# A change to a kernel

A Trainium2 kernel in raw Bass. Each change is traced through the code before it is run; then its result is given, and at the end why.

## The inputs

From the reference program:

~~~python
kernel_name = 'mk_macaron_d1_jaxref_r8_b293f8'
~~~

The reference program's inputs, by name, type and shape:

~~~text
L0_attn_x: float32 [2, 2048, 128]
L0_attn_rope_cos: float32 [508, 4]
L0_attn_rope_sin: float32 [508, 4]
L0_attn_wq: float32 [128, 128]
L0_attn_wk: float32 [128, 128]
L0_attn_wv: float32 [128, 128]
L0_attn_wo: float32 [128, 128]
L0_attn_q_norm_w: float32 [8]
L0_attn_k_norm_w: float32 [8]
L0_ffn_gate_w: float32 [8, 128]
L0_ffn_w_gate: float32 [8, 128, 176]
L0_ffn_w_up: float32 [8, 128, 176]
L0_ffn_w_down: float32 [8, 176, 128]
L0_ffn_sw_gate: float32 [128, 176]
L0_ffn_sw_up: float32 [128, 176]
L0_ffn_sw_down: float32 [176, 128]
L0_ffn_shared_gate_w: float32 [1, 128]
~~~

## The kernel

This version passes the check below. Parts that the changes do not touch are left out, as marked.

~~~python
from contextlib import ExitStack
import concourse.bass as bass
from concourse import mybir
# ... lines 4 to 9 stand in the diff
P = 128
D = 128
BATCH, SEQ = 2, 2048
T = BATCH * SEQ
NT = T // P
BLK = 512
NB = T // BLK
TPB = BLK // P
BPS = SEQ // BLK
E = 8
I = 176
R = (E + 1) * I
CH = -(-R // P)
TAIL = R - (CH - 1) * P
TAIL_UP = P // 2
assert 0 < TAIL <= TAIL_UP and E * I <= (CH - 1) * P
HEADS, HD = 16, 8
HD1 = HD + 1
BH = BATCH * HEADS
PATCH = 508
KT = SEQ // P
LN_EPS, RMS_EPS = 1e-5, 1e-6
BUFS = 3
# ... lines 33 to 35 left out
PRIME = 1
W_PIECE = 208
PAIRS = [(0, 0), (0, 1), (0, 2), (1, 0), (1, 1), (2, 0)]
# ... lines 39 to 44 left out
HI, LO = 0, 1
PASSES = [(HI, HI), (HI, LO), (LO, HI)]
def flat(a):
    return a[:] if len(a.shape) == 2 else a[:].rearrange("p c d -> p (c d)")
def prime(eng, *sems):
    for s in sems:
        eng.sem_inc(s, PRIME)
def build(nc, x_in, rope_cos, rope_sin, wq, wk, wv, wo, q_norm_w, k_norm_w, gate_w, w_gate, w_up,
          w_down, sw_gate, sw_up, sw_down, shared_gate_w, c_ident, c_expert_rows, c_block_rows,
          c_dim_rows, c_pair_rows, c_head_mean, c_swap, c_rank, out):
    x_dram = x_in.rearrange("b (n p) d -> p (b n) d", p=P)
    out_dram = out.rearrange("b (n p) d -> p (b n) d", p=P)
# ... lines 57 to 62 stand in the diff
        def sb(name, shape, dt=F32):
            return ctx.enter_context(nc.sbuf_tensor(name, shape, dt))
        def sem(name):
            return ctx.enter_context(nc.semaphore(name))
        ps = ctx.enter_context(nc.psum_tensor("ps", [P, 8, BLK], F32))
        x = sb("x", [P, NT, D])
        stats = sb("stats", [P, NT, 6])
        xnT = [sb("xnT" + part, [P, T], F32R) for part in ("_hi", "_lo")]
        wgate = [sb("wgate" + part, [P, CH * P], F32R) for part in ("_hi", "_lo")]
        wup = [sb("wup" + part, [P, CH * P], F32R) for part in ("_hi", "_lo")]
# ... lines 73 to 79 stand in the diff
        gateT = [sb("gateT" + part, [P, P], F32R) for part in ("_hi", "_lo")]
        wqT = [sb("wqT" + part, [P, D], F32R) for part in ("_hi", "_lo")]
        wkT = [sb("wkT" + part, [P, D], F32R) for part in ("_hi", "_lo")]
        wvT = [sb("wvT" + part, [P, D], F32R) for part in ("_hi", "_lo")]
        woT = sb("woT", [P, D])
        norm_w = sb("norm_w", [P, 2])
        rope = sb("rope", [P, 2, BLK])
        logits = sb("logits", [P, NT, E + 1])
        v = sb("v", [P, BATCH, HEADS, KT, HD])
        combT = v[0:E + 1].rearrange("p b h t d -> p (b h t d)")
        q_head = [sb(f"q_head{i}", [P, SEQ], BF16) for i in range(BUFS)]
        k_head = [sb(f"k_head{i}", [P, SEQ], BF16) for i in range(BUFS)]
        vals = [sb(f"vals{i}", [P, KT, 32]) for i in range(BUFS)]
        with ExitStack() as weights_ctx:
            raw_w = [weights_ctx.enter_context(nc.sbuf_tensor("raw_" + w, [P, CH * P], F32))
                     for w in ("wgate", "wup", "wdown")]
            w_loaded = [sem("ld_" + w) for w in ("wgate", "wup", "wdown")]
            loaded = sem("ld_loaded")
# ... lines 98 to 104 stand in the diff
            def next_kept(name, shape, dt=F32):
                return next_ctx.enter_context(nc.sbuf_tensor("nx_" + name, shape, dt))
            nxt = Next(sem, next_kept, ps, x, stats, xnT, ident)
            expert_phase(nc, sem, "e1", ps, x, xnT, wgate, wup, wdown, comb_rows[0], comb_stored, ident, q_head,
                         stats=stats, beside=nxt)
        qk_loaded = [sem(f"qk_loaded{i}") for i in range(BUFS)]
        qk_stored = [sem(f"qk_stored{i}") for i in range(3)]
        qkv_phase(nc, sem, ps, xnT, (wqT, wkT, wvT), norm_w, head_mean, swap, rope, ident, v,
                  q_rows, k_rows, q_head, k_head, qk_loaded, qk_stored)
        with ExitStack() as sums_ctx:
# ... lines 115 to 126 stand in the diff
                         q_head + k_head[:1], out_dram=out_dram, beside=late, sums_stored=sums_stored)
def load_phase(nc, sem, sb, g):
    ps, ident, raw_w = g["ps"], g["ident"], g["raw_w"]
# ... lines 130 to 135 left out
    with ExitStack() as tmp:
# ... lines 137 to 148 left out
        def _(sp):
# ... lines 150 to 164 left out
            w_loaded, loaded = g["w_loaded"], g["loaded"]
# ... lines 166 to 170 left out
            sp.dma_start(raw_w[0][:, tail_up:tail_up + TAIL], g["sw_up"][:, I - TAIL:I]).then_inc(w_loaded[0], 16)
            full = E * I // P
            assert full * P == E * I and (CH - full - 1) * P < I <= (CH - full) * P
            down = raw_w[2][:].rearrange("p (c d) -> p c d", c=CH)
            sp.dma_start(down[:, 0:full, :],
# ... lines 176 to 182 stand in the diff
            sp.wait_ge(consts, 16 * 15)
        @block.gpsimd
        def _(pool):
# ... lines 186 to 188 left out
        def _(act):
# ... lines 190 to 194 left out
        def _(pe):
            pe.wait_ge(consts, 16 * 15)
            for i in range(4):
                pe.transpose(ps[:, i, 0:D], raw[:, i, :], ident[:]).then_inc(turned, 1)
# ... lines 199 to 209 left out
        def _(dve):
# ... lines 211 to 226 left out
            small = [(g[w], ps[:, i, 0:D]) for i, w in enumerate(("wqT", "wkT", "wvT"))]
# ... lines 228 to 230 left out
            dve.tensor_copy(g["woT"][:], ps[:, 3, 0:D]).then_inc(copied, 1)
# ... lines 232 to 244 left out
def norm_phase(nc, sem, tag, ps, x, stats, xnT, ident, gateT=None, logits=None,
               weights=(), late=None):
    step = sem(tag + "_step")
# ... lines 248 to 254 left out
    scored_kept = sem(tag + "_scored_kept")
    back = sem(tag + "_back")
    kept = sem(tag + "_kept")
    TURNED, SCORED, BACK, BANKS = 0, 3, 5, 3
    NE = E + 1
# ... lines 260 to 262 left out
        total = tb("total", [P, NT])
        diff = tb("diff", [P, NT])
        within = tb("within", [P, NT])
        mean = tb("mean", [P, NT])
        between = tb("between", [P, NT])
        spread = tb("spread", [P, NT])
        var = tb("var", [P, NT])
        std = tb("std", [P, NT])
        rstd = tb("rstd", [P, NT])
        xn = tb("xn", [P, 2, TPB, D])
        scoresT = tb("scoresT", [NE, 2, BLK])
# ... lines 274 to 307 left out
            def route(b):
                pe.wait_ge(rest, b + 1)
                if b >= 2:
                    pe.wait_ge(scored_kept, b - 1)
                for n, (wp, xp) in enumerate(PASSES):
                    last = pe.matmul(ps[:, SCORED + b % 2, :], gateT[wp][:], xnT[xp][:, b * BLK:(b + 1) * BLK],
                                     start=(n == 0), stop=(n == len(PASSES) - 1))
                last.then_inc(scored, 1)
            def turn_back(b):
                pe.wait_ge(scored_kept, b + 1)
                if b >= 2:
                    pe.wait_ge(kept, b - 1)
                for j in range(TPB):
                    last = pe.transpose(ps[:, BACK + b % 2, j * NE:(j + 1) * NE], scoresT[:, b % 2, j * P:(j + 1) * P],
                                        ident[0:NE, 0:NE])
                last.then_inc(back, 1)
# ... lines 324 to 373 left out
    step = sem(tag + "_step")
    shifted = sem(tag + "_shifted")
    exped = sem(tag + "_exped")
    split = sem(tag + "_split")
    turned = sem(tag + "_turned")
    kept = [sem(f"{tag}_kept{i}") for i in range(2)]
    NE = E + 1
# ... lines 381 to 388 left out
        first = tb("first", [P, NT, E])
# ... lines 390 to 392 left out
        comb = tb("comb", [P, NT, NE])
# ... lines 394 to 457 left out
def expert_phase(nc, sem, tag, ps, x, xnT, wgate, wup, wdown, comb_rows, comb_stored, ident, room, stats=None,
# ... lines 459 to 471 left out
    rows = [P] * (CH - 1) + [TAIL]
# ... lines 473 to 480 left out
    with ExitStack() as tmp:
# ... lines 482 to 485 left out
        part = tb("part", [P, 2, BLK])
# ... lines 487 to 582 left out
        def _(dve):
# ... lines 584 to 598 left out
            for s in range(N + DOWN_AFTER + DRAIN):
# ... lines 600 to 604 left out
                if c == CH - 1 and 0 <= blk < NB:
                    dve.wait_ge(turned, blk + 1)
                    tiles = x[:, blk * TPB:(blk + 1) * TPB, :].rearrange("p n d -> p (n d)")
                    dve.scalar_tensor_tensor(tiles, ps[:, YT, :], 0.5, tiles, ALU.mult, ALU.add).then_inc(added, 1)
                blk, j = divmod(s - DOWN_AFTER - 1 - CH, CH)
                if stats is not None and j < TPB and 0 <= blk < NB:
                    if j == 0:
                        dve.wait_ge(added, blk + 1 + PRIME)
                    dve.bn_stats(stats[:, blk * TPB + j, :], x[:, blk * TPB + j, :]).then_inc(beside.counted, 1)
                beside.beside_dve(dve, s, SIDE)
        @block.sync
        def _(sp):
            def load(n):
                blk, c = divmod(n, CH)
                for a, b, expert in pieces[c]:
                    row = comb_rows[expert:expert + 1, blk * BLK:(blk + 1) * BLK]
                    sp.dma_start(cw[a:b, n % CW, :], row.broadcast_to([b - a, BLK])).then_inc(cw_loaded[n % CW], 16)
            def store(blk):
                sp.wait_ge(added, blk + 1 + PRIME)
                sp.dma_start(out_dram[:, blk * TPB:(blk + 1) * TPB, :],
                             x[:, blk * TPB:(blk + 1) * TPB, :]).then_inc(stored, 16)
# ... lines 626 to 641 stand in the diff
            if out_dram is not None:
                store(NB - 1)
            if out_dram is not None:
                sp.wait_ge(stored, 16 * NB)
def qkv_phase(nc, sem, ps, xnT, weights, norm_w, head_mean, swap, rope, ident, v, q_rows, k_rows,
              q_head, k_head, qk_loaded, stored):
    projected = sem("qk_projected")
# ... lines 649 to 654 left out
    inverted = sem("qk_inverted")
    widened = sem("qk_widened")
    spread = sem("qk_spread")
# ... lines 658 to 668 left out
    ORDER = turned_blocks + [n for n in range(NB) if n not in turned_blocks]
# ... lines 670 to 675 left out
    FACTORS = 2 * TPB * HEADS
    PARTS = 3
    with ExitStack() as tmp:
# ... lines 679 to 683 left out
        inv = tb("inv", [P, FACTORS])
# ... lines 685 to 690 left out
        def _(pe):
            def project(m):
                cols = ORDER[m] * BLK
                for i in range(2):
                    if m >= 2:
                        pe.wait_ge(normed, 2 * (m - 2) + i + 1)
                    for n, (wp, xp) in enumerate(PASSES):
                        last = pe.matmul(ps[:, QK + 2 * (m % 2) + i, :], weights[i][wp][:], xnT[xp][:, cols:cols + BLK],
                                         start=(n == 0), stop=(n == len(PASSES) - 1))
                    last.then_inc(projected, 1)
# ... lines 701 to 824 left out
        def _(pool):
# ... lines 826 to 831 left out
        def _(sp):
            for m in range(NB):
                b, n = divmod(ORDER[m], BPS)
                for i, rows in enumerate((q_rows, k_rows)):
                    sp.wait_ge(part2, 2 * m + i + 1)
                    heads = rows[b * HEADS:(b + 1) * HEADS, :, :, n * BLK:(n + 1) * BLK]
                    sp.dma_start(heads.rearrange("h d j t -> (h d) j t"), parts[:, m % PARTS, i, :, :]).then_inc(stored[m % PARTS], 16)
# ... lines 839 to 846 left out
def load_head(sp, q, k, q_rows, k_rows, loaded):
    for base in (HALF, 0):
        for part in range(3):
            first = PAIRS.index((part, 0))
            times = 3 - part
            rows = slice(base + first * HD, base + (first + times) * HD)
            same = q_rows[:, part, :].unsqueeze(0).broadcast_to([times, HD, SEQ])
# ... lines 854 to 866 stand in the diff
    CHUNKS = 2
    TILES = SEQ // P // 2
    PAIRS_OF_UNIT = 2 * TILES
    STEPS = UNITS * KT
    ENTRIES = KT * CHUNKS + 1
    LEAD = PAIRS_OF_UNIT + 12
    TURN = 9
    WEIGH_AFTER = 2
    SRING = 3
    MRING = 2
    VSTEPS = 4
    HALF_BLK = BLK // 2
    TAIL_FROM = STEPS - LEAD + 1
# ... lines 880 to 882 left out
    max_reduced = sem("at_max_reduced")
# ... lines 884 to 899 left out
    with ExitStack() as tmp:
# ... lines 901 to 907 left out
        prob = tmp.enter_context(nc.sbuf_tensor("at_prob", [P, PROBS, CHUNKS, BLK], F32))
        block = tmp.enter_context(nc.Block())
        S, M, O = 0, SRING, SRING + 2 * MRING
        @block.gpsimd
        def _(pool):
# ... lines 913 to 915 left out
            def split(u):
                i, at = u % BUFS, u * VSTEPS
# ... lines 918 to 920 left out
                pool.tensor_tensor(mparts[i][:, 0, :], neg[i][:], zero[:], ALU.add).then_inc(max_split, 1)
                pool.wait_ge(max_split, at + 1)
                pool.tensor_tensor(res[:], neg[i][:], mparts[i][:, 0, :], ALU.subtract).then_inc(max_split, 1)
                pool.wait_ge(max_split, at + 2)
                pool.tensor_tensor(mparts[i][:, 1, :], res[:], zero[:], ALU.add).then_inc(max_split, 1)
                pool.wait_ge(max_split, at + 3)
# ... lines 927 to 932 left out
            for u in range(UNITS):
                split(u)
                h, half = divmod(u, 2)
# ... lines 936 to 942 stand in the diff
                h, half = divmod(u, 2)
                sp.wait_ge(exped, turned_at(u) + 1)
                sp.dma_start(q[h % BUFS][MROW:MROW + MR, half * SEQ // 2:(half + 1) * SEQ // 2], mrows[:]).then_inc(max_placed, 16)
            def store_sums(h):
                sp.wait_ge(sums_kept, h + 1 + PRIME)
                halves = sum_rows[h].rearrange("d (a j t) -> j d a t", a=2, j=4)
                for j in range(4):
                    sp.dma_start(halves[j], sums[32 * j:32 * j + HD1, :].rearrange("d (a t) -> d a t", a=2)).then_inc(sums_stored, 16)
# ... lines 951 to 959 left out
            for h in range(BH):
# ... lines 961 to 963 left out
                if h >= 1 and h - 1 + BUFS < BH:
                    sp.wait_ge(weighed, head_done(h - 1))
# ... lines 966 to 975 stand in the diff
                if t >= PROBS:
                    act.wait_ge(weighed, t - PROBS + 1 + PRIME)
                for c in range(CHUNKS):
                    n = entry(t, c)
                    act.wait_ge(scored, n + 1)
                    act.activation(prob[:, t % PROBS, c, :], ps[:, S + n % SRING, :], ACT.Exp).then_inc(exped, 1)
            def keep_sums(h):
                act.wait_ge(weighed, head_done(h))
                act.wait_ge(sums_stored, 16 * SUM_DMAS * h + PRIME)
                act.activation(sums[:], ps[:, O, :], ACT.Copy).then_inc(sums_kept, 1)
# ... lines 986 to 1005 left out
        def _(pe):
# ... lines 1007 to 1027 left out
            def scores(t, c):
                u, g = divmod(t, KT)
                h, half = divmod(u, 2)
                n, at = entry(t, c), (2 * half + c) * BLK
# ... lines 1032 to 1054 left out
            for t in range(STEPS + WEIGH_AFTER):
                u, g = divmod(t, KT)
                for c in range(CHUNKS):
                    if t < STEPS:
                        scores(t, c)
                    if t + LEAD < STEPS:
                        maxima(t + LEAD, c)
                if t >= WEIGH_AFTER:
# ... lines 1063 to 1071 stand in the diff
                u, j = divmod(r, PAIRS_OF_UNIT)
                if j == 0 and u >= BUFS:
                    dve.wait_ge(max_found, u - BUFS + 1)
                dve.wait_ge(max_scored, r + 1)
                at = M + 2 * (r % MRING)
                dve.tensor_reduce(mx[u % BUFS][:, j // 2, j % 2:j % 2 + 1], ps[:, at:at + 2, :].rearrange("p a t -> p (a t)"),
                                  AX.X, ALU.max).then_inc(max_reduced, 1)
            def find(u):
                i = u % BUFS
                dve.wait_ge(max_reduced, (u + 1) * PAIRS_OF_UNIT)
                if u >= BUFS:
                    dve.wait_ge(max_split, (u - BUFS + 1) * VSTEPS)
                dve.tensor_reduce(neg[i][:], mx[i][:], AX.X, ALU.max, negate=True).then_inc(max_found, 1)
            for r in range(STEPS):
# ... lines 1086 to 1109 stand in the diff
        self.normed = sem("lt_normed")
        self.turned = sem("lt_turned")
# ... lines 1112 to 1119 stand in the diff
        self.exped = sem("lt_exped")
        self.split = sem("lt_split")
        self.comb_turned = sem("lt_comb_turned")
# ... lines 1123 to 1164 stand in the diff
        dve.wait_ge(self.projected, blk + 1)
        tiles = self.x[:, blk * TPB:(blk + 1) * TPB, :].rearrange("p n d -> p (n d)")
        dve.tensor_tensor(tiles, self.ps[:, bank, :], tiles, ALU.add).then_inc(self.added, 1)
# ... lines 1168 to 1200 stand in the diff
            n = blk * TPB + j
            last = dve.tensor_scalar(self.xn[:, blk % 2, j, :], self.x[:, n, :], self.small[:, 3, n:n + 1],
                                     self.small[:, 8, n:n + 1], ALU.subtract, ALU.mult)
        last.then_inc(self.normed, 1)
    def turn(self, pe, blk, bank, ring):
        pe.wait_ge(self.normed, blk + 1)
        if blk >= ring:
            pe.wait_ge(self.logits_kept, blk - ring + 1)
        for j in range(TPB):
            last = pe.transpose(self.ps[:, bank, j * P:(j + 1) * P], self.xn[:, blk % 2, j, :], self.ident[:])
        last.then_inc(self.turned, 1)
    def keep_high(self, act, blk, bank):
        act.wait_ge(self.turned, blk + 1)
        act.activation(self.xnT[HI][:, blk * BLK:(blk + 1) * BLK], self.ps[:, bank, :], ACT.Copy).then_inc(self.high, 1)
    def keep_low(self, dve, blk, bank):
        cols = slice(blk * BLK, (blk + 1) * BLK)
        dve.wait_ge(self.high, blk + 1)
# ... lines 1218 to 1245 stand in the diff
    def exps(self, act, b):
# ... lines 1247 to 1252 left out
    def route(self, dve, b, stage):
        NE, NH = E + 1, NT // BATCH
        ex, prob, key, first, both, rest = [self.wide[:, i, :, :] for i in range(6)]
        top, comb, ex9 = self.top, self.comb, self.ex9
        lg = self.logits[:, self.tiles(b), 0:E]
        rank = self.rank[:].unsqueeze(1).broadcast_to([P, NH, E])
# ... lines 1259 to 1285 left out
        elif stage == 7:
            self.then(dve, dve.tensor_tensor(both, both, first, ALU.add))
            self.then(dve, dve.tensor_tensor(top[:, 4, :], top[:, 0, :], top[:, 1, :], ALU.add))
        elif stage == 8:
            self.then(dve, dve.reciprocal(top[:, 5, :], top[:, 4, :]))
# ... lines 1291 to 1418 stand in the diff
    ROOTED = (63, 89, 114)
# ... lines 1420 to 1422 left out
    def __init__(self, sem, kept, ps, x, stats, xnT, ident):
        self.ps, self.x, self.stats, self.xnT, self.ident = ps, x, stats, xnT, ident
        self.counted = sem("nx_counted")
        self.step = sem("nx_step")
# ... lines 1427 to 1431 left out
        self.small = kept("small", [P, 9, NT])
        self.xn = kept("xn", [P, 2, TPB, D])
# ... lines 1434 to 1437 left out
    def vary(self, dve, k):
        a, b = self.GROUPS[k]
        t = slice(a * TPB, b * TPB)
        total, diff, within, mean, between, spread, var, _, _ = [self.small[:, i, t] for i in range(9)]
        even, odd = self.stats[:, t, 0:3], self.stats[:, t, 3:6]
        dve.wait_ge(self.counted, b * TPB)
        dve.tensor_tensor(total, even[:, :, 1], odd[:, :, 1], ALU.add).then_inc(self.step, 1)
        dve.tensor_tensor(diff, even[:, :, 1], odd[:, :, 1], ALU.subtract).then_inc(self.step, 1)
        dve.tensor_tensor(within, even[:, :, 2], odd[:, :, 2], ALU.add).then_inc(self.step, 1)
        dve.wait_ge(self.step, 7 * k + 3)
        dve.scalar_tensor_tensor(between, diff, 0.25, diff, ALU.mult, ALU.mult).then_inc(self.step, 1)
        dve.tensor_scalar(spread, within, 1.0 / D, LN_EPS, ALU.mult, ALU.add).then_inc(self.step, 1)
        dve.tensor_scalar(mean, total, 0.5, None, ALU.mult).then_inc(self.step, 1)
        dve.wait_ge(self.step, 7 * k + 6)
        dve.tensor_tensor(var, between, spread, ALU.add).then_inc(self.step, 1)
# ... lines 1453 to 1456 left out
    def invert(self, dve, k):
        t = slice(self.GROUPS[k][0] * TPB, self.GROUPS[k][1] * TPB)
        dve.wait_ge(self.rooted, 2 * k + 1)
        dve.reciprocal(self.small[:, 8, t], self.small[:, 7, t]).then_inc(self.rooted, 1)
        dve.wait_ge(self.rooted, 2 * k + 2)
    def normalize(self, dve, blk):
        if blk >= 2:
            dve.wait_ge(self.turned, blk - 1)
        for j in range(TPB):
            n = blk * TPB + j
            last = dve.tensor_scalar(self.xn[:, blk % 2, j, :], self.x[:, n, :], self.small[:, 3, n:n + 1],
                                     self.small[:, 8, n:n + 1], ALU.subtract, ALU.mult)
        last.then_inc(self.normed, 1)
    def turn(self, pe, blk, bank):
        pe.wait_ge(self.normed, blk + 1)
        if blk >= 1:
            pe.wait_ge(self.low, blk if blk < NB - 1 else blk - 1)
        for j in range(TPB):
            last = pe.transpose(self.ps[:, bank, j * P:(j + 1) * P], self.xn[:, blk % 2, j, :], self.ident[:])
        last.then_inc(self.turned, 1)
    def keep_high(self, act, blk, bank):
        act.wait_ge(self.turned, blk + 1)
        act.activation(self.xnT[HI][:, blk * BLK:(blk + 1) * BLK], self.ps[:, bank, :], ACT.Copy).then_inc(self.high, 1)
    def keep_low(self, dve, blk, bank):
        cols = slice(blk * BLK, (blk + 1) * BLK)
        dve.wait_ge(self.high, blk + 1)
        dve.tensor_tensor(self.xnT[LO][:, cols], self.ps[:, bank, :], self.xnT[HI][:, cols].bitcast(F32),
                          ALU.subtract).then_inc(self.low, 1)
    def beside_pe(self, pe, n, S):
        for blk in range(NB):
# ... lines 1487 to 1492 left out
        for blk in range(NB):
# ... lines 1494 to 1501 left out
        for blk in range(NB):
# ... lines 1503 to 1527 left out
        "rank": np.tile(np.arange(E, 0, -1, dtype=np.float32), (P, 1)),
# ... lines 1529 to 1547 left out
~~~

## The check

Each version is built for the chip and then run in the instruction-level simulator with its race detector on. The run must end, and the outputs must be finite and agree with the reference within bounds. A version can fail by a data race, a semaphore race, a deadlock, NaN or inf, wrong values, a read of memory that it has not written, or a refusal by the build. The simulator fills memory that was never written with NaN and refuses most reads of bytes that still belong to an earlier tile. The race detector takes semaphore waits and drains, with what follows from them, as order. Queue order serves between TensorE's matmuls and transposes, except in the row-tile case below; on another engine it does not order a compute instruction's write after an earlier compute instruction's read, whatever the distance. It also counts as data races, when nothing orders them, two engines on one PSUM bank and 32-partition quadrant, reads included; two matmuls from different row tiles of one tiling mode into one bank and quadrant; and two Pool instructions in which different Q7 cores both read or both write the same 16 partitions, the cores being counted from each operand's start partition. A wait on an engine's compute instruction covers its earlier compute instructions. Most reads of SBUF or PSUM bytes last written under another tensor's name are refused, padding included.

## Change 1, to the kernel above

~~~diff
--- before.py
+++ after.py
@@ -4,6 +4,7 @@
 F32 = mybir.dt.float32
 F32R = mybir.dt.float32r
 BF16 = mybir.dt.bfloat16
+I32 = mybir.dt.int32
 ALU = mybir.AluOpType
 ACT = mybir.ActivationFunctionType
 AX = mybir.AxisListType
@@ -57,6 +58,7 @@
     q_rows = nc.dram_tensor("q_rows", (BH, HD, 3, SEQ), BF16).ap()
     k_rows = nc.dram_tensor("k_rows", (BH, HD, 3, SEQ), BF16).ap()
     sum_rows = nc.dram_tensor("sum_rows", (BH, HD1, SEQ), F32).ap()
+    inv_rows = nc.dram_tensor("inv_rows", (BH, SEQ), F32).ap()
     comb_rows = [nc.dram_tensor("comb_rows" + tag, (E + 1, T), F32).ap() for tag in ("1", "3")]
     nc.disable_value_cache = True
     with ExitStack() as ctx:
@@ -73,7 +75,6 @@
         wdown = [sb("wdown" + part, [P, CH, D], F32R) for part in ("_hi", "_lo")]
         ident = sb("ident", [P, P])
         identb = sb("identb", [P, P], BF16)
-        block_rows = sb("block_rows", [P, NB, P])
         head_mean = sb("head_mean", [P, HEADS])
         swap = sb("swap", [P, P])
         rank = sb("rank", [P, E])
@@ -98,7 +99,7 @@
             load_phase(nc, sem, sb, locals())
             norm_phase(nc, sem, "n1", ps, x, stats, xnT, ident, gateT, logits,
                        weights=list(zip(raw_w, (wgate, wup, wdown), w_loaded, W_DMAS)),
-                       late=((loaded, 16 * 4),))
+                       late=((loaded, 16 * 3),))
         comb_stored = sem("r1_comb_stored")
         routing_phase(nc, sem, "r1", ps, logits, rank, ident, combT, comb_rows[0], comb_stored)
         with ExitStack() as next_ctx:
@@ -115,12 +116,8 @@
             def kept(name, shape, dt=F32):
                 return sums_ctx.enter_context(nc.sbuf_tensor("at_" + name, shape, dt))
             sums_stored = sem("sums_stored")
-            o_loaded = [sem(f"o_loaded{b}") for b in range(BATCH)]
-            o = kept("o", [P, BPS, BLK])
-            den = kept("den", [P, BLK])
-            inv = kept("inv", [P, BLK])
             late = Late(sem, kept, ps, x, stats, xnT, ident, gateT, logits, rank, combT, comb_rows[1], woT,
-                        block_rows, sum_rows, o, den, inv, o_loaded)
+                        sum_rows, inv_rows, sums_stored)
             attention_phase(nc, sem, kept, ps, v, identb, q_head, k_head, vals, q_rows, k_rows, qk_loaded,
                             qk_stored, sum_rows, sums_stored, late)
             expert_phase(nc, sem, "e3", ps, x, xnT, wgate, wup, wdown, comb_rows[1], late.comb_stored, ident,
@@ -176,7 +173,6 @@
                            g["w_down"].rearrange("e i h -> (e i) h").rearrange("(c p) h -> p c h", p=P)).then_inc(w_loaded[2], 16)
             sp.dma_start(down[:, full, :], g["sw_down"][0:P, :]).then_inc(w_loaded[2], 16)
             sp.dma_start(down[0:I - P, full + 1, :], g["sw_down"][P:I, :]).then_inc(w_loaded[2], 16)
-            sp.dma_start(g["block_rows"][:], g["c_block_rows"]).then_inc(loaded, 16)
             sp.dma_start(g["head_mean"][:], g["c_head_mean"]).then_inc(loaded, 16)
             sp.dma_start(g["swap"][:], g["c_swap"]).then_inc(loaded, 16)
             sp.dma_start(g["rank"][:], g["c_rank"]).then_inc(loaded, 16)
@@ -626,16 +622,14 @@
             if sums_stored is None:
                 sp.wait_ge(comb_stored, 16 * (NB // 2))
             else:
-                sp.wait_ge(comb_stored, 16)
+                sp.wait_ge(comb_stored, 16 * COMB_DMAS)
             for n in range(NB * CH):
-                if sums_stored is not None and n == 3:
-                    sp.wait_ge(sums_stored, 16 * SUM_DMAS * BH + PRIME)
-                    beside.load_sums(sp, 1)
                 if n >= CW:
                     sp.wait_ge(weighted, n - CW + 1)
-                if sums_stored is not None and n == BPS * CH:
-                    beside.store_comb(sp, 1)
-                    sp.wait_ge(comb_stored, 16 * 2)
+                if sums_stored is not None:
+                    beside.beside_sp(sp, n)
+                    if n == BPS * CH:
+                        sp.wait_ge(comb_stored, 16 * COMB_DMAS * 2)
                 load(n)
                 if out_dram is not None and n >= 2 * CH - 1 and n % CH == CH - 1:
                     store(n // CH - 1)
@@ -854,13 +848,13 @@
             sp.dma_start(q[rows, :], same).then_inc(loaded, 16)
             sp.dma_start(k[rows, :], k_rows[:, 0:times, :].rearrange("d j t -> j d t")).then_inc(loaded, 16)
 SUM_DMAS = BPS
-ROWS_OF_BATCH = HEADS * BPS
-def load_sums(sp, b, sum_rows, o, den, loaded):
-    heads = sum_rows[b * HEADS:(b + 1) * HEADS]
-    sp.dma_start(den[b * ROWS_OF_BATCH:(b + 1) * ROWS_OF_BATCH, :],
-                 heads[:, HD, :].rearrange("h (n t) -> h n t", n=BPS)).then_inc(loaded, 16)
-    for n in range(BPS):
-        sp.dma_start(o[:, n, :], heads[:, 0:HD, n * BLK:(n + 1) * BLK]).then_inc(loaded, 16)
+COMB_DMAS = 2
+COMB_TILES = NT // BATCH // COMB_DMAS
+SCORE_COLS = 16
+LAST_HEADS = 4
+GROUPS = ((0, HEADS, 8), (HEADS, BH - LAST_HEADS, 8), (BH - LAST_HEADS, BH, 32))
+DEN_COLS = (slice(0, 256), slice(256, 512), slice(512, 576))
+assert all((b - a) * m <= P and SEQ // m == c.stop - c.start for (a, b, m), c in zip(GROUPS, DEN_COLS))
 def attention_phase(nc, sem, kept, ps, v, identb, q, k, vals, q_rows, k_rows, qk_loaded, qk_stored,
                     sum_rows, sums_stored, late):
     UNITS = 2 * BH
@@ -936,7 +930,9 @@
                 if half == 0 and h >= 2 and h - 2 + BUFS < BH:
                     pool.wait_ge(weighed, head_done(h - 2))
                     place(h - 2 + BUFS)
-            late.power(pool, 0)
+                late.attention_pool(pool, u)
+            for k in range(2):
+                late.power(pool, k)
         @block.sync
         def _(sp):
             def place_maxima(u):
@@ -966,10 +962,9 @@
                     load(h - 1 + BUFS)
                 if h < BH - 1:
                     place_maxima(2 * h + 2)
-                if h == BH - 2:
-                    late.load_sums(sp, 0)
+                late.attention_sp(sp, h)
+            late.store_comb(sp, 0)
             store_sums(BH - 1)
-            late.store_comb(sp, 0)
         @block.scalar
         def _(act):
             def exps(t):
@@ -1063,9 +1058,9 @@
                     weigh(t - WEIGH_AFTER)
                 if g == TURN and u < UNITS - 1:
                     turn_maxima(u + 1)
-                late.tail_pe(pe, t - TAIL_FROM, M)
+                late.tail_pe(pe, t - TAIL_FROM, M, max_reduced, STEPS)
             for t in range(STEPS + WEIGH_AFTER, TAIL_FROM + late.TAIL):
-                late.tail_pe(pe, t - TAIL_FROM, M)
+                late.tail_pe(pe, t - TAIL_FROM, M, max_reduced, STEPS)
         @block.vector
         def _(dve):
             def reduce(r):
@@ -1086,24 +1081,25 @@
                 reduce(r)
                 if r >= PAIRS_OF_UNIT and r % PAIRS_OF_UNIT == 1:
                     find(r // PAIRS_OF_UNIT - 1)
+                late.attention_dve(dve, r, PAIRS_OF_UNIT)
             find(UNITS - 1)
             dve.wait_ge(values_placed, BH)
             late.tail_dve(dve, M)
-def rows_of(blk):
-    b = blk // BPS
-    return slice(b * ROWS_OF_BATCH, (b + 1) * ROWS_OF_BATCH)
 class Late:
     def __init__(self, sem, kept, ps, x, stats, xnT, ident, gateT, logits, rank, combT, comb_rows, woT,
-                 block_rows, sum_rows, o, den, inv, o_loaded):
+                 sum_rows, inv_rows, sums_stored):
         self.ps, self.x, self.stats, self.xnT, self.ident = ps, x, stats, xnT, ident
-        self.gateT, self.logits, self.rank, self.combT, self.comb_rows = gateT, logits, rank, combT, comb_rows
-        self.woT, self.block_rows, self.sum_rows = woT, block_rows, sum_rows
-        self.o, self.den, self.inv, self.o_loaded = o, den, inv, o_loaded
+        self.gateT, self.logits, self.rank, self.comb_rows = gateT, logits, rank, comb_rows
+        self.woT, self.sum_rows, self.inv_rows, self.sums_stored = woT, sum_rows, inv_rows, sums_stored
+        self.o_loaded = [sem(f"lt_o_loaded{g}") for g in range(len(GROUPS))]
+        self.den_loaded = [sem(f"lt_den_loaded{g}") for g in range(len(GROUPS))]
+        self.inv_stored = [sem(f"lt_inv_stored{g}") for g in range(len(GROUPS))]
+        self.inv_loaded = [sem(f"lt_inv_loaded{g}") for g in range(len(GROUPS))]
         self.inverted = sem("lt_inverted")
-        self.spread = sem("lt_spread")
         self.divided = sem("lt_divided")
         self.projected = sem("lt_projected")
         self.added = sem("lt_added")
+        self.counted = sem("lt_counted")
         self.step = sem("lt_step")
         self.exponent_set = sem("lt_exponent_set")
         self.powered = sem("lt_powered")
@@ -1112,8 +1108,6 @@
         self.high = sem("lt_high")
         self.low = sem("lt_low")
         self.scored = sem("lt_scored")
-        self.scored_kept = sem("lt_scored_kept")
-        self.back = sem("lt_back")
         self.logits_kept = sem("lt_logits_kept")
         self.chained = sem("lt_chained")
         self.shifted = sem("lt_shifted")
@@ -1123,42 +1117,62 @@
         self.comb_kept = sem("lt_comb_kept")
         self.comb_stored = sem("lt_comb_stored")
         NH = NT // BATCH
-        self.oT = kept("oT", [P, 2, BLK])
+        self.den = kept("den", [P, DEN_COLS[-1].stop])
+        self.inv = kept("inv", [P, DEN_COLS[-1].stop])
+        self.oT = kept("oT", [P, BPS, BLK])
+        self.xn = kept("xn", [P, 2, TPB, D])
         self.small = kept("small", [P, 9, NT])
-        self.xn = self.oT[:].rearrange("p i (t d) -> p i t d", d=D)
-        self.exponent = kept("exponent", [P, NT // BATCH])
-        self.scoresT = kept("scoresT", [E + 1, BLK])
+        self.exponent = kept("exponent", [P, 2 * TPB])
         self.ex9 = kept("ex9", [P, NH, 1])
         self.wide = kept("wide", [P, 6, NH, E])
         self.top = kept("top", [P, 6, NH])
         self.comb = kept("comb", [P, NH, E + 1])
+        self.combT = kept("combT", [COMB_TILES * (E + 1), COMB_DMAS, P])
         self.count = 0
     def tiles(self, b):
         return slice(b * NT // BATCH, (b + 1) * NT // BATCH)
-    def load_sums(self, sp, b):
-        load_sums(sp, b, self.sum_rows, self.o, self.den, self.o_loaded[b])
-    def invert(self, dve, b):
-        rows = rows_of(b * BPS)
-        dve.wait_ge(self.o_loaded[b], 16 * (1 + BPS))
-        dve.reciprocal(self.inv[rows, :], self.den[rows, :]).then_inc(self.inverted, 1)
-    def spread_out(self, pe, blk, bank, ring):
-        pe.wait_ge(self.inverted, blk // BPS + 1)
-        if blk >= ring:
-            pe.wait_ge(self.divided, blk - ring + 1)
-        pe.matmul(self.ps[:, bank, :], self.block_rows[rows_of(blk), blk, :], self.inv[rows_of(blk), :],
-                  start=True, stop=True).then_inc(self.spread, 1)
-    def divide(self, dve, blk, bank):
-        dve.wait_ge(self.spread, blk + 1)
-        if blk >= 2:
-            dve.wait_ge(self.projected, blk - 1)
-        dve.tensor_tensor(self.oT[:, blk % 2, :], self.o[:, blk % BPS, :], self.ps[:, bank, :],
-                          ALU.mult).then_inc(self.divided, 1)
+    def sums_of(self, blk):
+        return self.xnT[HI][:, blk * BLK:(blk + 1) * BLK].bitcast(F32)
+    def factors_of(self, blk):
+        return self.xnT[LO][:, blk * BLK:(blk + 1) * BLK].bitcast(F32)
+    def rows(self, part, g):
+        a, b, _ = GROUPS[g]
+        batch = a // HEADS
+        return self.xnT[part][(a - batch * HEADS) * HD:(b - batch * HEADS) * HD,
+                              batch * SEQ:(batch + 1) * SEQ].bitcast(I32)
+    def load_sums(self, sp, g):
+        a, b, m = GROUPS[g]
+        sp.wait_ge(self.sums_stored, 16 * SUM_DMAS * b + PRIME)
+        sp.dma_start(self.den[0:(b - a) * m, DEN_COLS[g]],
+                     self.sum_rows[a:b, HD, :].rearrange("h (m t) -> h m t", m=m)).then_inc(self.den_loaded[g], 16)
+        sp.dma_start(self.rows(HI, g), self.sum_rows[a:b, 0:HD, :].bitcast(I32)).then_inc(self.o_loaded[g], 16)
+    def invert(self, dve, g):
+        a, b, m = GROUPS[g]
+        rows = slice(0, (b - a) * m)
+        dve.wait_ge(self.den_loaded[g], 16)
+        dve.reciprocal(self.inv[rows, DEN_COLS[g]], self.den[rows, DEN_COLS[g]]).then_inc(self.inverted, 1)
+    def store_inverse(self, sp, g):
+        a, b, m = GROUPS[g]
+        sp.wait_ge(self.inverted, g + 1)
+        sp.dma_start(self.inv_rows[a:b, :].rearrange("h (m t) -> (h m) t", m=m),
+                     self.inv[0:(b - a) * m, DEN_COLS[g]]).then_inc(self.inv_stored[g], 16)
+    def load_inverse(self, sp, g):
+        a, b, _ = GROUPS[g]
+        sp.wait_ge(self.inv_stored[g], 16)
+        sp.dma_start(self.rows(LO, g), self.inv_rows[a:b, :].bitcast(I32).unsqueeze(1).broadcast_to([b - a, HD, SEQ])).then_inc(self.inv_loaded[g], 16)
+    def divide(self, pool, blk):
+        for g in ((0,), (1, 2))[blk // BPS]:
+            pool.wait_ge(self.o_loaded[g], 16)
+            pool.wait_ge(self.inv_loaded[g], 16)
+        if blk >= BPS:
+            pool.wait_ge(self.projected, blk - BPS + 1)
+        pool.tensor_tensor(self.oT[:, blk % BPS, :], self.sums_of(blk), self.factors_of(blk), ALU.mult).then_inc(self.divided, 1)
     def project(self, pe, blk, bank, ring):
         pe.wait_ge(self.divided, blk + 1)
         if blk >= ring:
             pe.wait_ge(self.added, blk - ring + 1)
         for j in range(TPB):
-            last = pe.matmul(self.ps[:, bank, j * D:(j + 1) * D], self.oT[:, blk % 2, j * P:(j + 1) * P], self.woT[:],
+            last = pe.matmul(self.ps[:, bank, j * D:(j + 1) * D], self.oT[:, blk % BPS, j * P:(j + 1) * P], self.woT[:],
                              start=True, stop=True)
         last.then_inc(self.projected, 1)
     def add(self, dve, blk, bank):
@@ -1168,33 +1182,32 @@
         dve.wait_ge(self.added, blk + 1)
         for j in range(blk * TPB, (blk + 1) * TPB):
             last = dve.bn_stats(self.stats[:, j, :], self.x[:, j, :])
-        last.then_inc(self.step, 1)
-    def vary(self, dve, b):
-        t, s = self.tiles(b), [self.small[:, i, self.tiles(b)] for i in range(9)]
-        total, diff, within, mean, between, spread, var, _, _ = s
+        last.then_inc(self.counted, 1)
+    def vary(self, dve, k):
+        t = slice(2 * k * TPB, 2 * (k + 1) * TPB)
+        total, diff, within, mean, between, spread, var, _, _ = [self.small[:, i, t] for i in range(9)]
         even, odd = self.stats[:, t, 0:3], self.stats[:, t, 3:6]
-        at = b * (BPS + 7) + BPS
-        dve.wait_ge(self.step, at)
+        dve.wait_ge(self.counted, 2 * (k + 1))
         dve.tensor_tensor(total, even[:, :, 1], odd[:, :, 1], ALU.add).then_inc(self.step, 1)
         dve.tensor_tensor(diff, even[:, :, 1], odd[:, :, 1], ALU.subtract).then_inc(self.step, 1)
         dve.tensor_tensor(within, even[:, :, 2], odd[:, :, 2], ALU.add).then_inc(self.step, 1)
-        dve.wait_ge(self.step, at + 3)
+        dve.wait_ge(self.step, 7 * k + 3)
         dve.scalar_tensor_tensor(between, diff, 0.25, diff, ALU.mult, ALU.mult).then_inc(self.step, 1)
         dve.tensor_scalar(spread, within, 1.0 / D, LN_EPS, ALU.mult, ALU.add).then_inc(self.step, 1)
         dve.tensor_scalar(mean, total, 0.5, None, ALU.mult).then_inc(self.step, 1)
-        dve.wait_ge(self.step, at + 6)
+        dve.wait_ge(self.step, 7 * k + 6)
         dve.tensor_tensor(var, between, spread, ALU.add).then_inc(self.step, 1)
     def set_exponent(self, pool):
         pool.memset(self.exponent[:], -0.5).then_inc(self.exponent_set, 1)
-    def power(self, pool, b):
-        if b == 0:
+    def power(self, pool, k):
+        t = slice(2 * k * TPB, 2 * (k + 1) * TPB)
+        if k == 0:
             pool.wait_ge(self.exponent_set, 1)
-        pool.wait_ge(self.step, (b + 1) * (BPS + 7))
-        pool.tensor_tensor(self.small[:, 8, self.tiles(b)], self.small[:, 6, self.tiles(b)], self.exponent[:],
-                           ALU.pow).then_inc(self.powered, 1)
+        pool.wait_ge(self.step, 7 * (k + 1))
+        pool.tensor_tensor(self.small[:, 8, t], self.small[:, 6, t], self.exponent[:], ALU.pow).then_inc(self.powered, 1)
     def normalize(self, dve, blk):
-        if blk % BPS == 0:
-            dve.wait_ge(self.powered, blk // BPS + 1)
+        if blk % 2 == 0:
+            dve.wait_ge(self.powered, blk // 2 + 1)
         if blk >= 2:
             dve.wait_ge(self.turned, blk - 1)
         for j in range(TPB):
@@ -1218,28 +1231,19 @@
         dve.tensor_tensor(self.xnT[LO][:, cols], self.ps[:, bank, :], self.xnT[HI][:, cols].bitcast(F32),
                           ALU.subtract).then_inc(self.low, 1)
     def score(self, pe, blk, bank):
+        NE = E + 1
         pe.wait_ge(self.low, blk + 1)
-        for n, (wp, xp) in enumerate(PASSES):
-            last = pe.matmul(self.ps[:, bank, :], self.gateT[wp][:], self.xnT[xp][:, blk * BLK:(blk + 1) * BLK],
-                             start=(n == 0), stop=(n == len(PASSES) - 1))
+        for j in range(TPB):
+            tokens = slice(blk * BLK + j * P, blk * BLK + (j + 1) * P)
+            for n, (xp, wp) in enumerate(PASSES):
+                last = pe.matmul(self.ps[:, bank, j * SCORE_COLS:(j + 1) * SCORE_COLS], self.xnT[xp][:, tokens],
+                                 self.gateT[wp][:, 0:SCORE_COLS], start=(n == 0), stop=(n == len(PASSES) - 1))
         last.then_inc(self.scored, 1)
-    def keep_scores(self, act, blk, bank):
+    def keep_logits(self, act, blk, bank):
         act.wait_ge(self.scored, blk + 1)
-        if blk >= 1:
-            act.wait_ge(self.back, blk)
-        act.activation(self.scoresT[:], self.ps[0:E + 1, bank, :], ACT.Copy).then_inc(self.scored_kept, 1)
-    def turn_back(self, pe, blk, bank):
-        NE = E + 1
-        pe.wait_ge(self.scored_kept, blk + 1)
-        for j in range(TPB):
-            last = pe.transpose(self.ps[:, bank, j * NE:(j + 1) * NE], self.scoresT[:, j * P:(j + 1) * P],
-                                self.ident[0:NE, 0:NE])
-        last.then_inc(self.back, 1)
-    def keep_logits(self, act, blk, bank):
-        NE = E + 1
-        act.wait_ge(self.back, blk + 1)
         act.activation(self.logits[:, blk * TPB:(blk + 1) * TPB, :],
-                       self.ps[:, bank, 0:TPB * NE].rearrange("p (n e) -> p n e", e=NE), ACT.Copy).then_inc(self.logits_kept, 1)
+                       self.ps[:, bank, 0:TPB * SCORE_COLS].rearrange("p (n e) -> p n e", e=SCORE_COLS)[:, :, 0:E + 1],
+                       ACT.Copy).then_inc(self.logits_kept, 1)
     def exps_shared(self, act, b):
         act.wait_ge(self.logits_kept, (b + 1) * BPS)
         act.activation(self.ex9[:], self.logits[:, self.tiles(b), E:E + 1], ACT.Exp, scale=-1.0).then_inc(self.exped, 1)
@@ -1291,128 +1295,157 @@
             self.then(dve, dve.tensor_tensor(both, both, prob, ALU.mult))
         else:
             if b:
-                dve.wait_ge(self.comb_turned, b * BPS)
+                dve.wait_ge(self.comb_turned, b)
             self.then(dve, dve.tensor_tensor(comb[:, :, 0:E], both, wide(top[:, 5, :]), ALU.mult))
             self.then(dve, dve.tensor_scalar(ex9[:], ex9[:], 1.0, None, ALU.add))
             dve.reciprocal(comb[:, :, E:NE], ex9[:]).then_inc(self.split, 1)
-    def turn_comb(self, pe, blk, bank, ring):
-        pe.wait_ge(self.split, blk // BPS + 1)
-        if blk >= ring:
-            pe.wait_ge(self.comb_kept, blk - ring + 1)
-        for j in range(TPB):
-            last = pe.transpose(self.ps[0:E + 1, bank, j * P:(j + 1) * P], self.comb[:, blk % BPS * TPB + j, :], self.ident[:])
+    def turn_comb(self, pe, b, bank):
+        pe.wait_ge(self.split, b + 1)
+        for g in range(COMB_DMAS):
+            tiles = self.comb[:, g * COMB_TILES:(g + 1) * COMB_TILES, :].rearrange("p n e -> p (n e)")
+            last = pe.transpose(self.ps[0:COMB_TILES * (E + 1), bank, g * P:(g + 1) * P], tiles, self.ident[:])
         last.then_inc(self.comb_turned, 1)
-    def keep_comb(self, dve, blk, bank):
-        dve.wait_ge(self.comb_turned, blk + 1)
-        dve.tensor_copy(self.combT[:, blk * BLK:(blk + 1) * BLK], self.ps[0:E + 1, bank, :]).then_inc(self.comb_kept, 1)
+    def keep_comb(self, dve, b, bank):
+        dve.wait_ge(self.comb_turned, b + 1)
+        if b:
+            dve.wait_ge(self.comb_stored, 16 * COMB_DMAS * b)
+        dve.tensor_copy(self.combT[:], self.ps[0:COMB_TILES * (E + 1), bank, 0:COMB_DMAS * P].rearrange("q (g p) -> q g p", p=P)).then_inc(self.comb_kept, 1)
     def store_comb(self, sp, b):
-        cols = slice(b * SEQ, (b + 1) * SEQ)
-        sp.wait_ge(self.comb_kept, (b + 1) * BPS)
-        sp.dma_start(self.comb_rows[:, cols], self.combT[:, cols]).then_inc(self.comb_stored, 16)
-    TAIL = 30 + BPS
-    def tail_pe(self, pe, at, M):
-        if at in (3, 4, 6, 8):
-            blk = (3, 4, 6, 8).index(at)
-            self.spread_out(pe, blk, M + blk % 2, 2)
-        if at in (5, 7, 9, 11):
-            blk = (5, 7, 9, 11).index(at)
-            self.project(pe, blk, M + 2 + blk % 2, 2)
-        if 15 <= at < 15 + BPS:
-            self.turn(pe, at - 15, M + at - 15, BPS)
-        if 18 <= at < 18 + BPS:
-            self.score(pe, at - 18, M + at - 18)
-        if 20 <= at < 20 + BPS:
-            self.turn_back(pe, at - 20, M + at - 20)
-        if 30 <= at < 30 + BPS:
-            self.turn_comb(pe, at - 30, M + at - 30, BPS)
+        sp.wait_ge(self.comb_kept, b + 1)
+        for g in range(COMB_DMAS):
+            first = b * SEQ + g * COMB_TILES * P
+            rows = self.comb_rows[:, first:first + COMB_TILES * P].rearrange("e (n p) -> n e p", p=P)
+            sp.dma_start(rows, self.combT[:, g, :]).then_inc(self.comb_stored, 16)
+    def attention_sp(self, sp, h):
+        if h == 18:
+            self.load_sums(sp, 0)
+        if h == 22:
+            self.store_inverse(sp, 0)
+        if h == 24:
+            self.load_inverse(sp, 0)
+        if h == 28:
+            self.load_sums(sp, 1)
+        if h == 29:
+            self.store_inverse(sp, 1)
+        if h == 30:
+            self.load_inverse(sp, 1)
+    def attention_dve(self, dve, r, pairs):
+        if r == 43 * pairs + 8:
+            self.invert(dve, 0)
+        if r == 60 * pairs + 8:
+            self.invert(dve, 1)
+    def attention_pool(self, pool, u):
+        if 52 <= u < 52 + BPS:
+            self.divide(pool, u - 52)
+    PROJECTS = (1, 2, 4, 5)
+    TAIL_TURNS = (10, 11, 12, 13)
+    TAIL_SCORES = (13, 14, 15, 16)
+    TAIL_COMB = 29
+    TAIL = TAIL_COMB + 1
+    def tail_pe(self, pe, at, M, max_reduced, steps):
+        for blk in range(BPS):
+            if at == self.PROJECTS[blk]:
+                pe.wait_ge(max_reduced, steps - 1 if blk < 2 else steps)
+                self.project(pe, blk, M + blk, BPS)
+            if at == self.TAIL_TURNS[blk]:
+                self.turn(pe, blk, M + blk, BPS)
+            if at == self.TAIL_SCORES[blk]:
+                self.score(pe, blk, M + blk)
+        if at == self.TAIL_COMB:
+            self.turn_comb(pe, 0, M)
     def tail_act(self, act, at, M):
-        if 16 <= at < 16 + BPS:
-            self.keep_high(act, at - 16, M + at - 16)
-        if 19 <= at < 19 + BPS:
-            self.keep_scores(act, at - 19, M + at - 19)
-        if 21 <= at < 21 + BPS:
-            self.keep_logits(act, at - 21, M + at - 21)
-        if at == 26:
+        for blk in range(BPS):
+            if at == self.TAIL_TURNS[blk] + 1:
+                self.keep_high(act, blk, M + blk)
+            if at == self.TAIL_SCORES[blk] + 1:
+                self.keep_logits(act, blk, M + blk)
+        if at == self.TAIL_SCORES[-1] + 1:
             self.exps_shared(act, 0)
+        if at == self.TAIL_SCORES[-1] + 2:
             self.exps(act, 0)
     def tail_dve(self, dve, M):
-        self.invert(dve, 0)
-        for blk in range(BPS + 1):
-            if blk < BPS:
-                self.divide(dve, blk, M + blk % 2)
-            if blk >= 1:
-                self.add(dve, blk - 1, M + 2 + (blk - 1) % 2)
-        self.vary(dve, 0)
         for blk in range(BPS):
-            self.normalize(dve, blk)
-            if blk >= 1:
-                self.keep_low(dve, blk - 1, M + blk - 1)
-        self.keep_low(dve, BPS - 1, M + BPS - 1)
+            self.add(dve, blk, M + blk)
+            if blk % 2:
+                self.vary(dve, blk // 2)
+        self.normalize(dve, 0)
+        self.normalize(dve, 1)
+        self.normalize(dve, 2)
+        self.keep_low(dve, 0, M)
+        self.normalize(dve, 3)
+        for blk in range(1, BPS):
+            self.keep_low(dve, blk, M + blk)
         for stage in range(10):
             self.route(dve, 0, stage)
-        for blk in range(BPS):
-            self.keep_comb(dve, blk, M + blk)
-    TURNS = (19, 21, 26, 32)
+        self.keep_comb(dve, 0, M)
+    SIDE_DIVIDES = (5, 7, 9, 11)
+    SIDE_PROJECTS = (8, 10, 12, 14)
+    SIDE_VARIED = (11, 15)
+    SIDE_NORMS = (13, 17, 19, 23)
+    TURNS = (15, 19, 21, 25)
+    SIDE_COMB = 42
     def leave_bank(self, pe, blk):
         if blk == 0:
             pe.wait_ge(self.added, NB)
-        elif blk < 3:
-            pe.wait_ge(self.logits_kept, BPS + 2 * blk)
-        elif blk == 3:
-            pe.wait_ge(self.comb_kept, NB)
+        elif blk == 1:
+            pe.wait_ge(self.logits_kept, NB)
+    def beside_sp(self, sp, n):
+        if n == 2:
+            self.load_sums(sp, 2)
+        if n == 6:
+            self.store_inverse(sp, 2)
+        if n == 8:
+            self.load_inverse(sp, 2)
+        if n == BPS * CH - 1:
+            self.store_comb(sp, 1)
     def beside_pe(self, pe, n, S):
         for i in range(BPS):
             blk = BPS + i
-            if n == 6 + 2 * i:
-                self.spread_out(pe, blk, S[0], 1)
-            if n == 8 + 2 * i:
-                self.project(pe, blk, S[1], 1)
+            if n == self.SIDE_PROJECTS[i]:
+                self.project(pe, blk, S[i % 2], 2)
             if n == self.TURNS[i]:
                 self.turn(pe, blk, S[i % 2], 2)
             if n == self.TURNS[i] + 3:
                 self.score(pe, blk, S[i % 2])
-            if n == self.TURNS[i] + 5:
-                self.turn_back(pe, blk, S[i % 2])
-            if n == 46 + i:
-                self.turn_comb(pe, blk, S[i % 2], 2)
+        if n == self.SIDE_COMB:
+            self.turn_comb(pe, 1, S[0])
     def beside_pool(self, pool, n):
-        if n == 16:
-            self.power(pool, 1)
+        for i in range(BPS):
+            if n == self.SIDE_DIVIDES[i]:
+                self.divide(pool, BPS + i)
+        for i in range(2):
+            if n == self.SIDE_VARIED[i]:
+                self.power(pool, 2 + i)
     def beside_act(self, act, n, S):
         for i in range(BPS):
             blk = BPS + i
             if n == self.TURNS[i] + 1:
                 self.keep_high(act, blk, S[i % 2])
             if n == self.TURNS[i] + 4:
-                self.keep_scores(act, blk, S[i % 2])
-            if n == self.TURNS[i] + 6:
                 self.keep_logits(act, blk, S[i % 2])
-        if n == 40:
+        if n == 33:
             self.exps_shared(act, 1)
             self.exps(act, 1)
     def beside_dve(self, dve, n, S):
-        if n == 4:
-            self.invert(dve, 1)
-        if n == 15:
-            self.vary(dve, 1)
+        if n == 0:
+            self.invert(dve, 2)
         for i in range(BPS):
             blk = BPS + i
-            if n == 6 + 2 * i:
-                self.divide(dve, blk, S[0])
-            if n == 8 + 2 * i:
-                self.add(dve, blk, S[1])
-            if n == self.TURNS[i] - 2:
+            if n == self.SIDE_PROJECTS[i]:
+                self.add(dve, blk, S[i % 2])
+            if n == self.SIDE_NORMS[i]:
                 self.normalize(dve, blk)
             if n == self.TURNS[i] + 1:
                 self.keep_low(dve, blk, S[i % 2])
-            if n == 46 + i:
-                self.keep_comb(dve, blk, S[i % 2])
-        if n == 38:
+        for i in range(2):
+            if n == self.SIDE_VARIED[i]:
+                self.vary(dve, 2 + i)
+        if n == 31:
             self.route(dve, 1, 0)
-        if 40 <= n < 45:
-            self.route(dve, 1, 2 * (n - 40) + 1)
-            if n < 44:
-                self.route(dve, 1, 2 * (n - 40) + 2)
+        if 33 <= n < 42:
+            self.route(dve, 1, n - 32)
+        if n == self.SIDE_COMB:
+            self.keep_comb(dve, 1, S[0])
 class Next:
     GROUPS = ((0, 4), (4, 6), (6, 8))
     VARIED = (61, 87, 113)
~~~

### Trace

1. Hunks in order.
- `I32` added; DRAM `inv_rows` (32, 2048) added.
- `block_rows` and its DMA go; `late` wait 16*4 becomes 16*3.
- `o`, `den`, `inv` leave `build`.
- The expert-phase `sync` counts comb stores by `COMB_DMAS` = 2 and calls `beside_sp`.
- `GROUPS` (heads 0-16, 16-28, 28-32) and `DEN_COLS` appear.
- Attention hooks: pool `attention_pool` and two `power`s, sync `attention_sp`, PE `max_reduced` waits, vector `attention_dve`.
- `Late`: sums and inverses pass through `xnT`; Pool divides; `vary`/`power` work on block pairs; scores use tokens as output rows; comb turns as 72 rows; new schedules.

2. Removed load. Four DMAs incremented `loaded`: block_rows, head_mean, swap, rank. Three remain and the wait is 48. The only printed users of `block_rows` were in `Late` and go with it.

3. Space. Freed per partition: block_rows 4096, o 8192, den and inv 4096, oT 4096, scoresT 2048. Added: den and inv 4608, oT 8192, xn 4096, combT 1024. The total falls, so space is no issue.

4. Shapes of the groups. Group 0: 16*8 = 128 den rows of 256; group 1: 12*8 = 96 rows of 256; group 2: 4*32 = 128 rows of 64, columns 512:576. `rows` gives partitions 0:128 of columns 0:2048, then 0:96 and 96:128 of columns 2048:4096. Head h, dim d lands at 8*(h%16)+d, the order that `o` had. Every byte read by `divide` is written: block 4 waits for groups 1 and 2 in both parts. The I32 views carry fp32 bits without a cast and under the `xnT` name.

5. Can `load_sums(0)` see partial stores? It waits for 16*4*16+1. `keep_sums(h)` waits for `16 * SUM_DMAS * h + PRIME` before head h may be stored, so heads are stored one after another and no later head can fill the count. At h = 18 and h = 28, heads up to 17 and 27 must have been issued; the loop leaves only `store_sums(BH - 1)` for afterwards, and the lines that issue the others (961-963) are left out. The former load at h = 30 needed the same sequence.

6. Does vector block too early? `invert(0)` sits at r = 43*16+8 = 696, where PE is near t = 668 (LEAD 28). Sync at h = 18 waits for unit 38's turn, near t = 37*16+9 = 601. `invert(1)` is at r = 968, t near 940; sync at h = 28 needs t near 921. The maxima ring lets PE run that far. `store_inverse(0)` at h = 22 and `(1)` at h = 29 come later than the inversions (t near 729 and 953). No cycle.

7. Pool at u = 52 waits for `inv_loaded[0]`, issued by sync at h = 24, near t = 793; unit 52 is found at r = 849, t near 821. Sync does not need Pool's unit 52 for h = 24. The first four `oT` slots are fresh; block 4 waits `projected` 1 before slot 0. All Pool operands are SBUF and start at partition 0, so its Q7 cores match.

8. Tail PSUM. STEPS = 1024. The last maxima, r = 1022 and 1023, use M, M+1 and M+2, M+3. `project` 0 and 1 wait `max_reduced` 1023; 2 and 3 wait 1024. Each bank is thus released. `turn(0)` waits normed 1, which follows all four vector adds, since a wait covers earlier instructions. `score` waits `low`, itself after `high`, which clears both readers of the bank.

9. Tail wait cycle? PE: turn 0, 1, 2, then at 13 score 0 before turn 3. Vector: normalize 0, 1, 2 (turned 1), keep_low 0, normalize 3 (turned 2). ACT: high 0, 1, 2, then logits 0, high 3. Score 0 needs low 1, which needs high 1 from ACT at 11; turn 3 needs normed 4. Each is issued ahead of its waiter. Pool's `power(0)` follows its unit loop, whose last maxima turn is at t = 1001, ahead of turn 0 at t = 1007.

10. Statistics. `counted` reaches 2(k+1) before `vary(k)`; `step` is 7 per k, with waits 7k+3 and 7k+6. `power(k)` waits 7(k+1), so the mean is complete as well when `normalize` passes `powered`. The exponent tile has 8 columns, matching the slice.

11. Scores. Output is 128 tokens by 16 columns at j*16; three passes with the first `start`. The Trainium skill's PSUM page says a start clears the bank's bits, not data; each group closes before the next opens, so no sum is lost. `keep_logits` reads columns 0:9 only. `PASSES` with swapped names gives the same three products.

12. Comb. 8 tiles * 9 = 72 columns turn to 72 rows, row n*9+e; the DRAM view `n e p` has that order. Two DMAs per half give 32, then 64, matching both waits. `keep_comb(1)` waits 32 before reusing `combT`. `store_comb(0)` moved ahead of `store_sums(31)`: the comb chain does not need head 31's sums, so no cycle.

13. Expert phase start. Vector at n = 0 waits `den_loaded[2]`, issued by sync at n = 2, now behind `if n >= CW`. With CW of 3 or more nothing stands before it. Pool at n = 5 waits for the inverse issued at sync n = 8, which needs weighted 9-CW. CW and the engine of `weighted` are left out; a small ring could make a cycle, and this stays open.

14. Side banks. Projects use S0, S1 at n = 8, 10, 12, 14, each guarded by `added`. Turn 4 (n = 15, S0) waits normed 5, issued at 13 after add 6 at 12. Turn 5 (n = 19, S1) waits normed 6 at 17, after add 7 at 14. Turn 6 waits logits 5, turn 7 logits 6. `leave_bank` protects one shared bank, evidently S1, since comb now uses S0 only and its comb wait went. Is turn 5 after the expert's own vector read of that bank? That read comes near s = 13+DOWN_AFTER. `VARIED[0]` = 61 against the last statistic of block 3 at 56+DOWN_AFTER gives DOWN_AFTER at most 5. For 4 or less the read is at or before s = 17 and precedes `beside_dve` of 17. The gap from 13 to 17 in `SIDE_NORMS` fits that. The constant is left out.

15. Later side steps. Logits 7 are at 29, route 0 at 31, stages 1 to 9 at 33 to 41, the comb turn at 42, the store at 51, the wait at 52. Block 4 of the experts starts at n = 52 and its `xnT` was finished at turn 7 plus one, n = 26.

16. Forecast: no printed line fails. The riskiest new access is the reuse of `xnT` columns as staging; it is closed by the chain divided, projected, added, powered, normed, turned, high, and by `load_sums` waiting on `sums_stored`. The residual risk is a deadlock through CW or a bank race on S1 in unseen lines. A pass is expected.

Verdict before the run: it passes the check (chance of passing: 77 in 100).

### Result

The version passed the check. It also gave the right result on a Trainium2 chip.

## Why change 1 passed

A near version produced NaN or inf:

~~~text
NonfiniteError: sum_rows has 971 nan elements, 0.18520355224609375%
~~~

From that version to this one:

~~~diff
--- before.py
+++ after.py
@@ -5,4 +5,5 @@
 F32R = mybir.dt.float32r
 BF16 = mybir.dt.bfloat16
+I32 = mybir.dt.int32
 ALU = mybir.AluOpType
 ACT = mybir.ActivationFunctionType
@@ -1139,5 +1140,5 @@
         batch = a // HEADS
         return self.xnT[part][(a - batch * HEADS) * HD:(b - batch * HEADS) * HD,
-                              batch * SEQ:(batch + 1) * SEQ].bitcast(BF16)
+                              batch * SEQ:(batch + 1) * SEQ].bitcast(I32)
     def load_sums(self, sp, g):
         a, b, m = GROUPS[g]
@@ -1145,5 +1146,5 @@
         sp.dma_start(self.den[0:(b - a) * m, DEN_COLS[g]],
                      self.sum_rows[a:b, HD, :].rearrange("h (m t) -> h m t", m=m)).then_inc(self.den_loaded[g], 16)
-        sp.dma_start(self.rows(HI, g), self.sum_rows[a:b, 0:HD, :].bitcast(BF16)).then_inc(self.o_loaded[g], 16)
+        sp.dma_start(self.rows(HI, g), self.sum_rows[a:b, 0:HD, :].bitcast(I32)).then_inc(self.o_loaded[g], 16)
     def invert(self, dve, g):
         a, b, m = GROUPS[g]
@@ -1159,5 +1160,5 @@
         a, b, _ = GROUPS[g]
         sp.wait_ge(self.inv_stored[g], 16)
-        sp.dma_start(self.rows(LO, g), self.inv_rows[a:b, :].bitcast(BF16).unsqueeze(1).broadcast_to([b - a, HD, 2 * SEQ])).then_inc(self.inv_loaded[g], 16)
+        sp.dma_start(self.rows(LO, g), self.inv_rows[a:b, :].bitcast(I32).unsqueeze(1).broadcast_to([b - a, HD, SEQ])).then_inc(self.inv_loaded[g], 16)
     def divide(self, pool, blk):
         for g in ((0,), (1, 2))[blk // BPS]:
@@ -1423,5 +1424,5 @@
             if n == self.TURNS[i] + 4:
                 self.keep_logits(act, blk, S[i % 2])
-        if n == 31:
+        if n == 33:
             self.exps_shared(act, 1)
             self.exps(act, 1)
@@ -1440,6 +1441,8 @@
             if n == self.SIDE_VARIED[i]:
                 self.vary(dve, 2 + i)
-        if 31 <= n < 41:
-            self.route(dve, 1, n - 31)
+        if n == 31:
+            self.route(dve, 1, 0)
+        if 33 <= n < 42:
+            self.route(dve, 1, n - 32)
         if n == self.SIDE_COMB:
             self.keep_comb(dve, 1, S[0])
~~~

The easiest place to break was the staging of fp32 sums in `xnT`. `self.rows(HI, g)` and `self.sum_rows[a:b, 0:HD, :].bitcast(I32)` keep four-byte elements of one integer dtype on both sides, so the DMA copies bits; `sums_of` then views them as `F32` for `divide`.

The near version used `.bitcast(BF16)` there. Its message counts 971 NaN as 0.18520355224609375% of the elements read, which gives 524288. Group 0 holds 16 * 8 * 2048 = 262144 fp32 values, or 524288 bf16 halves, and groups 1 and 2 would give 393216 and 131072, so the DMA named is the sums load of `load_sums` for group 0. The diff also moves `exps` and `route` of batch 1 in the expert phase tagged `e3`; that load comes earlier, in the attention phase, and does not depend on them. A low half of a good fp32 value is arbitrary mantissa bits, and some patterns spell a bf16 NaN. Roughly one in 256 of 262144 low halves, about 1000, fits 971.

The deciding rule comes from the message: the checker tests a DMA's elements for finiteness in the dtype of the view. Integer views give it no NaN to find. The inverse load had the same exposure; no run shows it failing. Both near views had one dtype, so by the Trainium skill's DMA page no cast arises and the bytes would likely arrive intact on a chip (not run).

Order is kept by the `sums_stored` wait in `load_sums` and by `o_loaded` and `inv_loaded` in `divide`.

The trace in hindsight. The forecast was right. Step 4 came nearest to the deciding point with "The I32 views carry fp32 bits without a cast", but never asked what a floating-point half-word view would do under the finiteness check.

Step 5 is false in "At h = 18 and h = 28, heads up to 17 and 27 must have been issued": group 0 waits for 16*4*16+1 = 1025, so only heads up to 15 are needed at `h == 18`; 27 is right for group 1.

Steps 13 and 14 rested on left-out lines, `CW`, `DOWN_AFTER` and the use of `leave_bank`, and "evidently S1" was an inference; the removed `leave_bank` waits on `logits_kept` 6 and 8 (blocks 5 and 7, both on `S[1]`) support it. In step 15, n = 26 is where block 7's `xnT` is finished; block 4's own is finished at n = 16, so the conclusion stands. The pass settles for the simulator that neither the deadlock nor the S1 bank race occurs.

To carry over. When a DMA moves fp32 data through a bitcast view, check whether the view's dtype can read half of a good value as NaN under a finiteness check; a same-width integer view on both sides avoided it here.
